# A change to a kernel

A Trainium2 kernel in raw Bass. Each change is traced through the code before it is run; then its result is given, and at the end why.

## The inputs

The reference program's inputs, by name, type and shape:

~~~text
x: float32 [128, 64, 128]
ctx_768: float32 [128, 64, 96]
g_xattn: float32 [2]
g_ffn: float32 [2]
L0_xattn_Wq: float32 [128, 512]
L0_xattn_Wk: float32 [96, 512]
L0_xattn_Wv: float32 [96, 512]
L0_xattn_Wo: float32 [512, 128]
L0_xattn_bo: float32 [128]
L0_ffn_gate_query: float32 [16, 128]
L0_ffn_log_temp: float32 []
L0_ffn_w1: float32 [16, 128, 512]
L0_ffn_b1: float32 [16, 512]
L0_ffn_w2: float32 [16, 512, 128]
L0_ffn_b2: float32 [16, 128]
L1_xattn_Wq: float32 [128, 1024]
L1_xattn_Wk: float32 [96, 1024]
L1_xattn_Wv: float32 [96, 1024]
L1_xattn_Wo: float32 [1024, 128]
L1_xattn_bo: float32 [128]
L1_ffn_Wr: float32 [128, 8]
L1_ffn_br: float32 [8]
L1_ffn_W1: float32 [8, 128, 128]
L1_ffn_b1: float32 [8, 128]
L1_ffn_W2: float32 [8, 128, 128]
L1_ffn_b2: float32 [8, 128]
~~~

## The kernel

This version passes the check below. Parts that the changes do not touch are left out, as marked.

~~~python
from contextlib import ExitStack
import concourse.bass as bass
from concourse import mybir
F32 = mybir.dt.float32
F16 = mybir.dt.float16
U32 = mybir.dt.uint32
I32 = mybir.dt.int32
ALU = mybir.AluOpType
ACT = mybir.ActivationFunctionType
AX = mybir.AxisListType
P = 128
B, N, D, DC = 128, 64, 128, 96
NT = B * N // P
DH = 64
NE, CAP, DFF = 16, 32, 512
FT = DFF // P
ITERS = 6
NE1, TOPK = 8, 2
EPS = 1e-5
class Step:
    def __init__(self, reg, mult, off):
        self.reg, self.mult, self.off = reg, mult, off
    def __add__(self, k):
        return Step(self.reg, self.mult, self.off + k)
    def __sub__(self, k):
        return self + (-k)
    def div(self, g):
        return Step(self.reg, self.mult // g, self.off // g)
    def mod(self, m):
        assert self.reg is None or self.mult % m == 0
        return self.off % m
    def inside(self, n):
        return True if self.reg is not None else 0 <= self.off < n
    def upto(self, n):
        return self if self.reg is not None or self.off <= n else Step(None, 0, n)
    def times(self, k, add=0):
        if self.reg is None:
            return self.off * k + add
        return self.reg * (self.mult * k) + (self.off * k + add)
    @property
    def value(self):
        return self.times(1)
class Counter:
    def __init__(self, handle, start):
        self.handle, self.start = handle, start
def wait(eng, sem, step, per=1, add=0):
    if isinstance(sem, Counter):
        sem, add = sem.handle, add + sem.start
    if step.reg is None and step.times(per, per + add) <= 0:
        return
    eng.wait_ge(sem, step.times(per, per + add))
def pipeline(eng, body, first, last, lo, hi, unroll):
    a = -(-lo // unroll) * unroll
    n = max(0, (hi - a) // unroll)
    b = a + n * unroll
    for j in range(first, a):
        body(Step(None, 0, j))
    if n:
        with eng.Fori(0, n) as i:
            for u in range(unroll):
                body(Step(i, unroll, a + u))
    for j in range(b, last):
        body(Step(None, 0, j))
def program(nc, I, out):
    with ExitStack() as whole:
        _build(nc, whole, I, out)
def _build(nc, whole, I, out):
    made = {}
    def sb(ctx, name, shape, dt):
        made[name] = made.get(name, 0) + 1
        return ctx.enter_context(nc.sbuf_tensor(f"{name}_{made[name]}", shape, dt))
    def ps(ctx, name, shape, dt):
        made[name] = made.get(name, 0) + 1
        return ctx.enter_context(nc.psum_tensor(f"{name}_{made[name]}", shape, dt))
    def sem(name):
        return nc.alloc_semaphore(name=name)
    class Sems:
        def __init__(self, stage):
            self.stage, self.all = stage, {}
        def __getitem__(self, name):
            if name not in self.all:
                self.all[name] = sem(f"{self.stage}_{name}")
            return self.all[name]
        def close(self):
            nc.clear_and_free_semaphores(list(self.all.values()))
            nc.all_engine_barrier()
    def load_all(eng, s, pairs):
        for to, frm in pairs:
            eng.dma_start(to, frm).then_inc(s, 16)
        return 16 * len(pairs)
    x = sb(whole, "x", [P, NT, D], F32)
    ident16 = sb(whole, "ident16", [P, P], F16)
    ident32 = sb(whole, "ident32", [P, P], F32)
    token_of_p = sb(whole, "token_of_p", [P, 1], F32)
    block_of_p = sb(whole, "block_of_p", [P, 1], F32)
    iota256 = sb(whole, "iota256", [P, 256], F16)
    eps_col = sb(whole, "eps_col", [P, 1], F32)
    zero_col = sb(whole, "zero_col", [P, 1], F32)
    gates = sb(whole, "gates", [P, 4], F32)
    tanh_g = sb(whole, "tanh_g", [P, 4], F32)
    half_g = sb(whole, "half_g", [P, 1], F32)
    stats = sb(whole, "stats", [P, NT, 6], F32)
    mean = sb(whole, "mean", [P, NT], F32)
    rstd = sb(whole, "rstd", [P, NT], F32)
    xv = I["x"].rearrange("b n d -> (b n) d").rearrange("(t p) d -> p t d", p=P)
    cv = I["ctx_768"].rearrange("b n d -> (b n) d").rearrange("(t p) d -> p t d", p=P)
    ov = out.rearrange("b n d -> (b n) d").rearrange("(t p) d -> p t d", p=P)
    def tile_of(t, tensor):
        return tensor[:, bass.ds(t.value, 1), :].rearrange("p o d -> p (o d)")
    def column_of(t, tensor):
        return tensor[:, bass.ds(t.value, 1)]
    def queue_stats(e, t):
        return e.bn_stats(tile_of(t, stats), tile_of(t, x))
    S0 = Sems("init")
    with nc.Block() as block:
        @block.sync
        def _(e):
            for c in range(0, NT, 16):
                e.dma_start(x[:, c:c + 16, :], xv[:, c:c + 16, :]).then_inc(S0[f"x{c}"], 16)
        @block.scalar
        def _(e):
            n = load_all(e, S0["gates"], [(gates[:, 0:2], I["g_xattn"].partition_broadcast(P)),
                                        (gates[:, 2:4], I["g_ffn"].partition_broadcast(P))])
            e.wait_ge(S0["gates"], n)
            e.wait_ge(S0["zero"], 1)
            e.activation(tanh_g[:], gates[:], ACT.Tanh, bias=zero_col[:]).then_inc(S0["tanh"], 1)
            e.wait_ge(S0["tanh"], 1)
            e.activation(half_g[:], tanh_g[:, 3:4], ACT.Copy, scale=1.0 / TOPK)
        @block.vector
        def _(e):
            e.memset(zero_col[:], 0.0).then_inc(S0["zero"], 1)
            e.memset(eps_col[:], EPS)
            for q in range(4):
                e.memset(block_of_p[32 * q:32 * q + 32, :], float(N * q))
            e.wait_ge(S0["iota"], 1)
            e.tensor_scalar(token_of_p[64:P, :], token_of_p[64:P, :], -float(N), None, ALU.add)
            for c in range(0, NT, 16):
                e.wait_ge(S0[f"x{c}"], 16)
                with e.Fori(0, 2) as i:
                    for u in range(8):
                        queue_stats(e, Step(i, 8, c + u))
        @block.gpsimd
        def _(e):
            e.memset(ident16[:], 0.0).then_inc(S0["id"], 1)
            e.memset(ident32[:], 0.0).then_inc(S0["id"], 1)
            e.wait_ge(S0["id"], 2)
            for m in (ident16, ident32):
                e.affine_select(out=m[:], in_=m[:], compare_op=ALU.not_equal, fill=1.0, base=0,
                                pattern=[[-1, P]], channel_multiplier=1)
            e.iota(token_of_p[:], [[0, 1]], base=0, channel_multiplier=1,
                   allow_small_or_imprecise_dtypes=True).then_inc(S0["iota"], 1)
            e.iota(iota256[:], [[1, 256]], base=0, channel_multiplier=0,
                   allow_small_or_imprecise_dtypes=True)
    def split(e_act, e_dve, s, k, raw, hi, lo):
        if e_act is not None:
            e_act.activation(hi, raw, ACT.Copy).then_inc(s["w_hi"], 1)
        if e_dve is not None:
            e_dve.wait_ge(s["w_hi"], k + 1)
            e_dve.tensor_tensor(lo, raw, hi, ALU.subtract).then_inc(s["w_lo"], 1)
    def products(pairs):
        (lh, ll), (rh, rl) = pairs
        return [(lh, rh), (lh, rl), (ll, rh)]
    def matmul3(e, to, left, right, start=True, stop=True, **flags):
        three = products((left, right))
        for n, (a, b) in enumerate(three):
            last = e.matmul(to, a, b, start=start and n == 0, stop=stop and n == 2, **flags)
        return last
    def queue_norm_vector(e, s, lnt):
        me, mo = stats[:, :, 1], stats[:, :, 4]
        e.tensor_tensor(lnt[:, 0, :], me, mo, ALU.subtract).then_inc(s["v"], 1)
        e.tensor_tensor(lnt[:, 1, :], stats[:, :, 2], stats[:, :, 5], ALU.add).then_inc(s["v"], 1)
        e.tensor_tensor(lnt[:, 2, :], me, mo, ALU.add).then_inc(s["v"], 1)
        e.wait_ge(s["v"], 3)
        e.tensor_scalar(mean[:], lnt[:, 2, :], 0.5, None, ALU.mult)
        e.scalar_tensor_tensor(lnt[:, 0, :], lnt[:, 0, :], D / 4.0, lnt[:, 0, :],
                               ALU.mult, ALU.mult).then_inc(s["v"], 1)
        e.wait_ge(s["v"], 4)
        e.tensor_tensor(lnt[:, 1, :], lnt[:, 1, :], lnt[:, 0, :], ALU.add).then_inc(s["v"], 1)
        e.wait_ge(s["sqrt"], 1)
        e.reciprocal(rstd[:], lnt[:, 2, :])
    def queue_norm_scalar(e, s, lnt):
        e.wait_ge(s["v"], 5)
        e.activation(lnt[:, 2, :], lnt[:, 1, :], ACT.Sqrt, bias=eps_col[:], scale=1.0 / D).then_inc(s["sqrt"], 1)
    def norm_statistics(tag):
        s = Sems(tag)
        with ExitStack() as c:
            lnt = sb(c, "lnt", [P, 3, NT], F32)
            with nc.Block() as block:
                @block.vector
                def _(e):
                    queue_norm_vector(e, s, lnt)
                @block.scalar
                def _(e):
                    queue_norm_scalar(e, s, lnt)
        s.close()
    def attention(tag, G, Wq, Wk, Wv, Wo, bo, gate):
        U = NT * G
        INNER = 512 * G
        s = Sems(tag)
        with ExitStack() as c:
# ... lines 201 to 215 left out
            E = sb(c, "E", [P, 2, 4, 2, N], F32)
            Ph = sb(c, "Ph", [P, 2, 2, 4, P], F16)
            PT = sb(c, "PT", [P, 2, 4, P], F16)
# ... lines 219 to 221 left out
            oT = sb(c, "oT", [P, G, 2, 4, P], F16)
            psQ = ps(c, "psQ", [P, 4, P], F32)
            psK = ps(c, "psK", [P, 4, P], F32)
            psV = ps(c, "psV", [P, 8, DH], F32)
            psS = ps(c, "psS", [P, 2, 512], F32)
            psT = ps(c, "psT", [P, 2, 4, P], F16)
            psO = ps(c, "psO", [P, 4, P], F32)
            psXY = ps(c, "psXY", [P, 512], F32)
            psX = psXY[:, 0:256].bitcast(F16).rearrange("p (k t) -> p k t", k=4)
            psY = psXY[:, 256:384]
            CT = 4
            def load_context(e, first, last):
                for t in range(first, last, CT):
                    e.dma_start(ctx32[:, t:t + CT, :], cv[:, t:t + CT, :]).then_inc(s["ctx"], 16)
                    e.wait_ge(s["ctx"], 16 * (t // CT + 1))
                    e.sem_inc(s["ctx_tiles"], CT)
            with nc.Block() as block:
# ... lines 239 to 245 left out
                def _(e):
                    load_all(e, s["w"], weights + [(bo_rep[:], bo.partition_broadcast(P))])
                    load_context(e, 0, 8)
                @block.scalar
                def _(e):
                    queue_norm_scalar(e, s, lnt)
                    e.wait_ge(s["w"], 16 * 5)
                    for k, p in enumerate(parts):
                        split(e, None, s, k, *p)
                @block.vector
                def _(e):
                    queue_norm_vector(e, s, lnt)
                    e.memset(vB[:].rearrange("p a b c d -> p (a b c d)").bitcast(U32), 0)
                    e.wait_ge(s["w"], 16 * 5)
                    e.tensor_scalar(bo_rep[:], bo_rep[:], gate, None, ALU.mult)
                    for k, p in enumerate(parts):
                        split(None, e, s, k, *p)
            def half(hp):
                return slice(64 * hp, 64 * hp + 64)
            def vblock(hl, par, hp):
                return vB[half(hp), par, hl, :, half(hp)]
            with nc.Block() as block:
                @block.sync
                def _(e):
                    load_context(e, 8, NT)
                @block.tensor
                def _(e):
                    def body(j):
                        if j.inside(U):
# ... lines 275 to 278 left out
                            for hp in range(2):
                                for b in range(2):
# ... lines 281 to 284 left out
                                    w = [wv[:, hl, 512 * g:512 * g + 512].rearrange(
                                        "p (k h d) -> p k h d", h=2, d=DH)[:, :, hp, :] for hl in range(2)]
                                    last = matmul3(e, psV[half(hp), 4 * b:4 * b + 4, :],
                                                   (cT[:, tp, 0, half(b)], cT[:, tp, 1, half(b)]), w)
                            last.then_inc(s["V"], 1)
# ... lines 290 to 306 left out
                        def project(dst, w, src, done, name):
                            g, tp = (j + 1).mod(2 * G) % G, (j + 1).mod(2 * G) // G
                            wait(e, s["xT"], (j + 1).div(G))
                            wait(e, s[done], j)
                            for pair in range(4):
                                a = 512 * g + 128 * pair
                                last = matmul3(e, dst[:, pair, :], (w[:, 0, a:a + P], w[:, 1, a:a + P]),
                                               (src[:, tp, 0, :], src[:, tp, 1, :]))
                            last.then_inc(s[name], 1)
# ... lines 316 to 349 left out
                def _(e):
                    def body(j):
                        if j.inside(U):
                            wait(e, s["V"], j)
                            wait(e, s["PV"], j - 2)
                            e.activation(vblock(0, j.mod(2), 0), psV[half(0)], ACT.Copy).then_inc(s["v_hi"], 1)
                        if (j - 1).inside(U):
                            par = (j - 1).mod(2)
# ... lines 358 to 361 left out
                        if j.inside(U):
                            e.activation(vblock(0, j.mod(2), 1), psV[half(1)], ACT.Copy).then_inc(s["v_hi"], 1)
                        if j.inside(U):
                            par = j.mod(2)
# ... lines 366 to 391 left out
                def _(e):
                    def body(j):
# ... lines 394 to 410 left out
                        if (j + 2).inside(U) and (j + 2).mod(2 * G) % G == 0:
                            t = (j + 2).div(G)
                            wait(e, s["ln"], t)
                            e.tensor_tensor(tile_of(t, x), tile_of(t, x), bo_rep[:], ALU.add).then_inc(s["bo"], 1)
                        if j.inside(U):
                            par = j.mod(2)
# ... lines 417 to 423 left out
                def _(e):
                    def body(j):
                        def value_lo(hp):
                            wait(e, s["v_hi"], j, 2, hp - 1)
                            e.tensor_tensor(vblock(1, j.mod(2), hp), psV[half(hp)], vblock(0, j.mod(2), hp),
                                            ALU.subtract).then_inc(s["v_lo"], 1)
                        if j.inside(U):
                            par = j.mod(2)
                            value_lo(0)
                            S = psS[:, :, 0:256].rearrange("p h (k l) -> p h k l", l=N)
# ... lines 434 to 441 left out
                        if ends:
# ... lines 443 to 445 left out
                            e.scalar_tensor_tensor(tile_of(t, x), psY, gate, tile_of(t, x),
                                                   ALU.mult, ALU.add).then_inc(s["res"], 1)
                        if j.inside(U):
                            value_lo(1)
# ... lines 450 to 453 left out
                        if j.inside(U):
                            wait(e, s["exp"], j)
                            e.tensor_reduce(den[:, par, :], E[:, par].rearrange("p k h l -> p (k h) l"),
                                            AX.X, ALU.add).then_inc(s["den"], 1)
                            wait(e, s["den"], j)
                            e.reciprocal(rden[:, par, :], den[:, par, :]).then_inc(s["rden"], 1)
                        if (j + 3).inside(U) and (j + 3).mod(2 * G) % G == 0:
                            t, tp = (j + 3).div(G), (j + 3).mod(2 * G) // G
                            wait(e, s["x_lo"], t - 2)
                            e.tensor_scalar(xcf[:, tp, 0:D], tile_of(t, x), column_of(t, mean), column_of(t, rstd),
                                            ALU.subtract, ALU.mult).then_inc(s["ln"], 1)
                        if (j - 1).inside(U):
                            g = (j - 1).mod(2 * G) % G
# ... lines 467 to 474 left out
        s.close()
    def expert_choice(tag, gate):
        norm_statistics(tag + "n")
        with ExitStack() as c:
            w1 = sb(c, "ew1", [P, 2, NE, DFF], F16)
            w2 = sb(c, "ew2", [P, 2, NE, FT, D], F16)
            idx16 = sb(c, "idx16", [P, NE * CAP], F16)
            gate_slot = sb(c, "gate_slot", [P, NE, 32], F32)
            tok_slot = sb(c, "tok_slot", [P, NE, 32], F32)
            b1T = sb(c, "eb1T", [P, NE * FT], F32)
            b2 = sb(c, "eb2", [64, NE, D], F16)
            select_tokens(tag + "s", w1, w2, idx16, gate_slot, tok_slot, b1T, b2)
            run_experts(tag + "e", gate, w1, w2, idx16, gate_slot, tok_slot, b1T, b2)
    def select_tokens(tag, w1, w2, idx16, gate_slot, tok_slot, b1T, b2):
        s = Sems(tag)
        with ExitStack() as c:
            lg = sb(c, "lg", [P, NE, N], F32)
            with ExitStack() as cl:
                gq32 = sb(cl, "gq32", [P, NE], F32)
                gq = sb(cl, "gq", [P, 2, NE], F16)
                LT = 4
                STEPS = NT // LT
# ... lines 497 to 499 left out
                L = sb(cl, "L", [NE, NT * P], F32)
# ... lines 501 to 504 left out
                    def _(e):
                        with nc.allow_non_contiguous_dma("a small weight, transposed once"):
                            e.dma_start(gq32[:], I["L0_ffn_gate_query"].rearrange("e d -> d e")).then_inc(s["gq"], 16)
                        wait(e, s["l"], Step(None, 0, STEPS - 1))
                        for k in range(NE):
                            e.dma_start(lg[:, k, :], L[k:k + 1].rearrange("e (b n) -> e b n", n=N))\
                             .then_inc(s["lg"], 16)
                        e.wait_ge(s["lg"], 16 * NE)
# ... lines 513 to 536 left out
                        def body(j):
                            if (j + 2).inside(STEPS):
                                par = (j + 2).mod(2)
                                wait(e, s["ln"], j + 2)
                                wait(e, s["X"], j)
                                e.activation(xn[:, par, 0], xnf[:, par], ACT.Copy).then_inc(s["x_hi"], 1)
                            if j.inside(STEPS):
                                wait(e, s["L"], j)
                                e.activation(L[:, bass.ds(j.times(LT * P), LT * P)], psL[:, j.mod(2)], ACT.Copy)\
                                 .then_inc(s["l"], 1)
                        pipeline(e, body, -2, STEPS, 2, STEPS - 2, 2)
                    @block.gpsimd
                    def _(e):
                        def body(j):
                            par = j.mod(2)
                            wait(e, s["x_hi"], j)
                            e.tensor_tensor(xn[:, par, 1], xnf[:, par], xn[:, par, 0], ALU.subtract)\
                             .then_inc(s["x_lo"], 1)
                        pipeline(e, body, 0, STEPS, 2, STEPS - 2, 2)
# ... lines 556 to 581 left out
            ROUNDS = CAP // 8
            row = sb(c, "row", [P, 4, N], F32)
# ... lines 584 to 593 left out
            with nc.Block() as block:
# ... lines 595 to 655 left out
                def _(e):
                    e.wait_ge(s["et"], 1)
                    e.reciprocal(temp[:, 2:3], temp[:, 1:2]).then_inc(s["rt"], 1)
                    e.wait_ge(s["rt"], 1)
                    e.tensor_scalar(lg[:], lg[:], temp[:, 2:3], None, ALU.mult).then_inc(s["t"], 1)
                    e.wait_ge(s["t"], 1)
                    with e.Fori(0, ITERS) as i:
                        j = Step(i, 1, 0)
                        for axis, n, tv, zv, mb in views:
# ... lines 665 to 667 left out
                            wait(e, s[f"e{axis}"], j)
                            e.tensor_reduce(total[:, 0:n], zv, AX.X, ALU.add).then_inc(s[f"s{axis}"], 1)
                            wait(e, s[f"l{axis}"], j)
                            e.tensor_tensor(m[:, 0:n], m[:, 0:n], total[:, 0:n], ALU.add).then_inc(s[f"u{axis}"], 1)
                            wait(e, s[f"u{axis}"], j)
                            e.tensor_tensor(tv, tv, mb, ALU.subtract).then_inc(s[f"t{axis}"], 1)
                            wait(e, s[f"t{axis}"], j)
                    e.wait_ge(s["aff"], 1)
                    for k0 in range(0, NE, 4):
                        for r in range(ROUNDS):
                            eight = slice(8 * r, 8 * r + 8)
                            chosen = k0 * ROUNDS + 4 * r
                            taken = k0 * (ROUNDS - 1) + 4 * r
# ... lines 681 to 698 left out
                    e.tensor_copy(gate_slot[:], psG[:])
                    e.tensor_scalar(tok_slot[:], psI[:], block_of_p[:], None, ALU.add)
                @block.tensor
                def _(e):
                    e.wait_ge(s["idx"], 1)
                    for k in range(NE):
                        for q in range(4):
                            e.matmul(psG[32 * q:32 * q + 32, k, :], vals[:, k, :], ident32[:, q::4],
                                     start=True, stop=True)
                            last = e.matmul(psI[32 * q:32 * q + 32, k, :], idx32[:, k, :], ident32[:, q::4],
                                            start=True, stop=True)
                    last.then_inc(s["slots"], 1)
        s.close()
    def run_experts(tag, gate, w1, w2, idx16, gate_slot, tok_slot, b1T, b2):
        s = Sems(tag)
        seeded = {n: Counter(s[n], 16) for n in ("xadd", "A")}
        GB = 16
        GT = GB * N // P
        ROWS = GB * CAP
        RT = ROWS // P
        NG = B // GB
        with ExitStack() as c:
            ones = sb(c, "ones", [64, P], F16)
            xnf = sb(c, "xnfe", [P, 2, D], F32)
            xn = sb(c, "xne", [P, 2, 2, D], F16)
            pick = sb(c, "pick", [P, 2, P], F16)
            sel = sb(c, "sel", [P, 2, NE * CAP], F16)
            xg = sb(c, "xg", [P, 2, 2 * NE, ROWS], F16)
            g32 = sb(c, "g32", [P, FT, ROWS], F32)
            h = sb(c, "h", [P, 2, 2, FT, ROWS], F16)
            put = sb(c, "put", [P, RT, 256], F16)
            eo32 = sb(c, "eo32", [P, RT, D], F32)
            eo = sb(c, "eo", [P, 2, RT, D], F16)
            psH = ps(c, "psH", [P, 4, 512], F32)
            psE = ps(c, "psE", [P, RT, D], F32)
            psA = ps(c, "psA", [P, GT, D], F32)
            psR = ps(c, "psR", [P, 512], F32)
            with nc.Block() as block:
                @block.sync
                def _(e):
                    for n in seeded.values():
                        e.sem_inc(n.handle, n.start)
                @block.vector
                def _(e):
                    e.memset(ones[:], 1.0)
            class At:
                def __init__(self, G, e, i=None):
                    self.G, self.e, self.i = G, e, i
                    self.par = e % 2
                    self.fixed = isinstance(G, int)
                    base = 0 if self.fixed else G * NE
                    if i is not None:
                        base = base + i * 4
                    reg = None if isinstance(base, int) else base
                    self.j = Step(reg, 0 if reg is None else 1, e + (G * NE if self.fixed else 0))
                    base = 0 if self.fixed else G * GT
                    if i is not None:
                        base = base + i * 2
                    reg = None if isinstance(base, int) else base
                    self.k, self.bp = (e + 1) // 2, (e + 1) % 2
                    self.t = Step(reg, 0 if reg is None else 1, GT + self.k + (G * GT if self.fixed else 0))
                def has(self, off):
                    return not self.fixed or 0 <= NE * self.G + self.e + off < NE * NG
                def has_tile(self, off):
                    return not self.fixed or GT * (self.G + 1) + self.k + off < NT
                def expert(self, off):
                    return (self.e + off) % NE if self.i is None else self.i * 4 + (self.e + off)
                def group(self, off):
                    return self.G + (self.e + off) // NE if self.i is None else self.G
                def rows(self, hl, off):
                    return xg[:, hl, bass.ds((self.group(off) & 1) * NE + self.expert(off), 1), :]\
                        .rearrange("p o r -> p (o r)")
            def gathered(parity, hl, batch):
                return xg[:, hl, bass.ds(parity * NE, NE), bass.ds(batch * CAP, CAP)]
            def rows_of(at):
                k = at.k if at.i is None else at.i * 2 + at.k
                parity = (at.G + 1 + (at.k // GT if at.i is None else 0)) & 1
                return [gathered(parity, hl, (k % GT if at.i is None else k) * 2 + at.bp) for hl in range(2)]
            def all_steps(eng, body, after_group):
                def group(G):
                    for k in (1, 2):
                        body(At(G, k))
                    fours = (NE - 4) // 4 - (isinstance(G, int) and G == NG - 2)
                    with eng.Fori(0, fours) as i:
                        for u in range(4):
                            body(At(G, 3 + u, i))
                    for k in range(3 + 4 * fours, NE + 1):
                        body(At(G, k))
                    after_group(G)
                for k in (-1, 0):
                    body(At(0, k))
                with eng.Fori(0, NG - 2) as G:
                    group(G)
                for G in (NG - 2, NG - 1):
                    group(G)
            with nc.Block() as block:
                @block.tensor
                def _(e):
                    def batch_rows(t, par):
                        e.matmul(psR[:], pick[:, par, :], idx16[:], start=True, stop=True).then_inc(s["R"], 1)
                    def take(t, par, bp, hl, to):
                        q = slice(64 * bp, 64 * bp + 64)
                        e.matmul(to, xn[q, par, hl, :], sel[q, par, :], start=True, stop=True).then_inc(s["g"], 1)
                    for k in range(GT + 1):
                        t = Step(None, 0, k)
                        wait(e, s["pick"], t)
                        wait(e, s["sel"], t - 1)
                        batch_rows(t, k % 2)
                        if k < GT:
                            wait(e, s["sel"], t)
                            wait(e, s["x_lo"], t)
                            wait(e, s["g_hi"], t - 1, 2)
                            wait(e, s["g_lo"], t - 1, 2)
                            for bp in range(2):
                                for hl in range(2):
                                    take(t, k % 2, bp, hl, psH[:, 2 * bp + hl, :])
                    def body(a):
                        j, par = a.j, a.par
                        tpar = a.k % 2
                        if a.has(1):
                            if a.e % NE == NE - 1:
                                t = Step(a.t.reg, a.t.mult, a.t.off - 1)
                                wait(e, s["g_hi"], t, 2)
                                wait(e, s["g_lo"], t, 2)
                            for ft in range(FT):
                                if ft == 2 and a.has_tile(0):
                                    if a.bp == 0:
                                        wait(e, s["sel"], a.t)
                                        wait(e, s["x_lo"], a.t)
                                    else:
                                        wait(e, s["g_lo"], a.t, 2, -1)
                                    take(a.t, tpar, a.bp, 0, psR[:])
                                wait(e, s["gelu"], j, FT, ft + 1 - FT)
                                last = matmul3(e, psH[:, ft, :],
                                               [w1[:, hl, bass.ds(a.expert(1), 1), ft * P:ft * P + P]
                                                .rearrange("p o f -> p (o f)") for hl in range(2)],
                                               [a.rows(hl, 1) for hl in range(2)])
                                last.then_inc(s["H"], 1)
                        if a.has(0):
                            wait(e, s["h_lo"], j, 2)
                            wait(e, s["gated"], j - 1)
                            e.matmul(psE[:], ones[:], b2[:, bass.ds(a.expert(0), 1), :].broadcast_to([64, RT, D]),
                                     start=True, stop=False, skip_group_check=True)
                        for r in range(RT):
                            if r == RT // 2 and a.has_tile(0):
                                wait(e, s["g_hi"], a.t, 2, a.bp - 1)
                                take(a.t, tpar, a.bp, 1, psR[:])
                            if a.has(0):
                                for ft in range(FT):
                                    last = matmul3(e, psE[:, r, :],
                                                   [h[:, par, hl, ft, r * P:r * P + P] for hl in range(2)],
                                                   [w2[:, hl, bass.ds(a.expert(0), 1), ft, :]
                                                    .rearrange("p o f -> p (o f)") for hl in range(2)],
                                                   False, ft == FT - 1, skip_group_check=True)
                        if a.has(0):
                            last.then_inc(s["E"], 1)
                        if a.bp == 1 and a.has_tile(1):
                            wait(e, s["pick"], a.t + 1)
                            wait(e, s["g_lo"], a.t, 2)
                            batch_rows(a.t + 1, 1 - tpar)
                        if a.has(-1):
                            wait(e, s["put"], j - 1, RT)
                            wait(e, s["eo_lo"], j - 1)
                            if a.e == 1 and a.i is None:
                                wait(e, seeded["xadd"], Step(None, 0, a.G - 1) if a.fixed else
                                     Step(a.G, 1, -1))
                            for r in range(RT):
                                for q in range(2):
                                    for hl in range(2):
                                        b = 2 * r + q
                                        last = e.matmul(psA[:, b, :], put[:, r, q * P:q * P + P], eo[:, hl, r, :],
                                                        start=a.e == 1 and b % 4 == 0 and hl == 0,
                                                        stop=a.e == NE and hl == 1, skip_group_check=True)
                            last.then_inc(s["A"], 1)
                    all_steps(e, body, lambda G: None)
                @block.scalar
                def _(e):
                    for k in range(GT + 1):
                        t = Step(None, 0, k)
                        wait(e, s["ln"], t)
                        wait(e, s["g"], t - 2, 4)
                        e.activation(xn[:, k % 2, 0], xnf[:, k % 2], ACT.Copy).then_inc(s["x_hi"], 1)
                        if k < GT:
                            for bp in range(2):
                                wait(e, s["g"], t, 4, 2 * bp + 1 - 3)
                                e.activation(gathered(0, 1, 2 * k + bp),
                                             psH[:, 2 * bp + 1, :].rearrange("p (e c) -> p e c", c=CAP), ACT.Copy)\
                                 .then_inc(s["g_lo"], 1)
                    def body(a):
                        j, par = a.j, a.par
                        def others():
                            if a.has(-1):
                                wait(e, s["gated"], j - 1)
                                wait(e, seeded["A"], j - 2)
                                e.activation(eo[:, 0], eo32[:], ACT.Copy).then_inc(s["eo_hi"], 1)
                            if a.has_tile(0):
                                wait(e, s["g"], a.t, 4, 2 * a.bp + 1 - 3)
                                e.activation(rows_of(a)[1], psR[:].rearrange("p (e c) -> p e c", c=CAP), ACT.Copy)\
                                 .then_inc(s["g_lo"], 1)
                            if a.bp == 1 and a.has_tile(1):
                                tpar = (a.k + 1) % 2
                                wait(e, s["ln"], a.t + 1)
                                wait(e, s["g"], a.t - 1, 4)
                                e.activation(xn[:, tpar, 0], xnf[:, tpar], ACT.Copy).then_inc(s["x_hi"], 1)
                        for ft in range(FT):
                            if ft == 2:
                                others()
                            if a.has(1):
# ... lines 907 to 909 left out
                                e.activation(g32[:, ft, :], psH[:, ft, :], ACT.Gelu_apprx_tanh,
                                             bias=b1T[:, bass.ds(a.expert(1) * FT + ft, 1)]).then_inc(s["gelu"], 1)
                                if ft % 2 == 1:
                                    wait(e, s["gelu"], j + 1, FT, ft + 1 - FT)
# ... lines 914 to 918 left out
                def _(e):
                    def queue_tile(t, par):
                        wait(e, s["R"], t - 2)
                        e.tensor_copy(pick[:, par].rearrange("p (b n) -> p b n", n=N),
                                      ident16[:, bass.ds(t.times(2), 2)].unsqueeze(2)
                                      .broadcast_to([P, 2, N])).then_inc(s["pick"], 1)
                        wait(e, s["x_lo"], t - 2)
                        e.tensor_scalar(xnf[:, par], tile_of(t, x), column_of(t, mean), column_of(t, rstd),
                                        ALU.subtract, ALU.mult).then_inc(s["ln"], 1)
                    def split_tile(t, par):
                        wait(e, s["x_hi"], t)
                        e.tensor_tensor(xn[:, par, 1], xnf[:, par], xn[:, par, 0], ALU.subtract)\
                         .then_inc(s["x_lo"], 1)
                    def select(t, par):
                        wait(e, s["R"], t)
                        wait(e, s["g"], t - 2, 4)
                        e.tensor_scalar(sel[:, par, :], psR[:], token_of_p[:], None, ALU.is_equal)\
                         .then_inc(s["sel"], 1)
                    def gather_hi(t, bp, to, frm):
                        wait(e, s["g"], t, 4, 2 * bp - 3)
                        e.tensor_copy(to, frm.rearrange("p (e c) -> p e c", c=CAP)).then_inc(s["g_hi"], 1)
                    queue_tile(Step(None, 0, 0), 0)
                    for k in range(GT + 1):
                        t = Step(None, 0, k)
                        split_tile(t, k % 2)
                        select(t, k % 2)
                        if k < GT:
                            queue_tile(t + 1, 1 - k % 2)
                            for bp in range(2):
                                gather_hi(t, bp, gathered(0, 0, 2 * k + bp), psH[:, 2 * bp, :])
                    def body(a):
                        j, par = a.j, a.par
                        next_tile = a.bp == 1 and a.has_tile(1)
                        if a.has(-1):
                            wait(e, seeded["A"], j - 2)
                            for r in range(RT):
                                e.tensor_scalar(put[:, r, :], iota256[:],
                                                tok_slot[:, bass.ds(a.expert(-1), 1),
                                                         bass.ds(a.group(-1) * RT + r, 1)]
                                                .rearrange("p o r -> p (o r)"),
                                                None, ALU.is_equal).then_inc(s["put"], 1)
                        if a.has_tile(0):
                            gather_hi(a.t, a.bp, rows_of(a)[0], psR[:])
                        if next_tile:
                            queue_tile(a.t + 1, (a.k + 1) % 2)
                        if a.has(-1):
                            wait(e, s["eo_hi"], j - 1)
                            e.tensor_tensor(eo[:, 1], eo32[:], eo[:, 0], ALU.subtract)\
                             .then_inc(s["eo_lo"], 1)
                        if next_tile:
                            split_tile(a.t + 1, (a.k + 1) % 2)
                        for q in range(2):
                            if a.has(1):
                                wait(e, s["h_hi"], j + 1, 2, q - 1)
                                wait(e, s["E"], j - 1)
                                e.tensor_tensor(h[:, 1 - par, 1, 2 * q:2 * q + 2, :], g32[:, 2 * q:2 * q + 2, :],
                                                h[:, 1 - par, 0, 2 * q:2 * q + 2, :], ALU.subtract)\
                                 .then_inc(s["h_lo"], 1)
                            if q == 0 and next_tile:
                                select(a.t + 1, (a.k + 1) % 2)
                        if a.has(0):
                            wait(e, s["E"], j)
                            wait(e, s["eo_lo"], j - 1)
                            g4 = gate_slot[:, bass.ds(a.expert(0), 1), bass.ds(a.group(0) * RT, RT)]\
                                .rearrange("p o r -> p (o r)")
                            e.tensor_tensor(eo32[:], psE[:], g4.unsqueeze(2).broadcast_to([P, RT, D]),
                                            ALU.mult).then_inc(s["gated"], 1)
                    def residual(G):
                        wait(e, seeded["A"], At(G, NE - 1).j)
                        for q in range(2):
                            xs = x[:, bass.ds(G * GT + 4 * q, 4), :]
                            last = e.scalar_tensor_tensor(xs, psA[:, 4 * q:4 * q + 4, :], gate, xs, ALU.mult, ALU.add)
                        last.then_inc(s["xadd"], 1)
                        wait(e, seeded["xadd"], Step(None, 0, G) if isinstance(G, int) else Step(G, 1, 0))
                        for k in range(GT):
                            queue_stats(e, Step(None, 0, G * GT + k) if isinstance(G, int) else Step(G, GT, k))
                    all_steps(e, body, residual)
        s.close()
    def routed(tag, so):
        norm_statistics(tag + "n")
        s = Sems(tag)
        with ExitStack() as c:
            w1 = sb(c, "rw1", [P, 2, NE1, D], F16)
            w2 = sb(c, "rw2", [P, 2, NE1, D], F16)
            b1s = sb(c, "b1s", [P, B, TOPK], F32)
            b2s = sb(c, "b2s", [P, B], F32)
            erow = sb(c, "erow", [1, B * TOPK], U32)
            with ExitStack() as cr:
                raw = sb(cr, "rraw", [P, 2, NE1, D], F32)
                wr32 = sb(cr, "wr32", [P, NE1], F32)
                wr = sb(cr, "wr", [P, 2, NE1], F16)
                br = sb(cr, "br", [P, NE1], F32)
                b12 = sb(cr, "b12", [NE1, 2, D], F32)
                x0 = sb(cr, "x0", [P, D], F32)
                st = sb(cr, "st", [P, 6], F32)
                mv = sb(cr, "mv", [P, 2], F32)
                sd = sb(cr, "sd", [P, 2], F32)
                xn0 = sb(cr, "xn0", [P, D], F32)
                xh0 = sb(cr, "xh0", [P, 2, D], F16)
# ... lines 1018 to 1022 left out
                at = sb(cr, "at", [P, TOPK], U32)
                oh = sb(cr, "oh", [P, TOPK, NE1], F32)
                i8 = sb(cr, "i8", [P, NE1], F32)
                ohT = sb(cr, "ohT", [NE1, TOPK, B], F32)
                psX0 = ps(cr, "psX0", [P, 2, P], F16)
                psC = ps(cr, "psC", [P, 512], F32)
                psB = ps(cr, "psB", [P, 512], F32)
                dram = nc.dram_tensor("choices", [B, TOPK], U32)
                with nc.Block() as block:
                    @block.sync
                    def _(e):
                        load_all(e, s["w"], [(raw[:, 0], I["L1_ffn_W1"].rearrange("e d f -> d e f")),
                                             (raw[:, 1], I["L1_ffn_W2"].rearrange("e d f -> d e f"))])
                        load_all(e, s["c"], [(wr32[:], I["L1_ffn_Wr"]), (br[:], I["L1_ffn_br"].partition_broadcast(P)),
                                             (b12[:, 0], I["L1_ffn_b1"]), (b12[:, 1], I["L1_ffn_b2"])])
                        load_all(e, s["x0"], [(x0[bp::2, :], x[64 * bp:64 * bp + 1, :, :]) for bp in range(2)])
                        e.wait_ge(s["at"], 1)
                        e.dma_start(dram.ap(), at[:]).then_inc(s["choices"], 16)
                        e.wait_ge(s["choices"], 16)
                        e.dma_start(erow[:], dram.ap().rearrange("b k -> (b k)").unsqueeze(0)).then_inc(s["erow"], 16)
                        e.wait_ge(s["erow"], 16)
                    @block.gpsimd
                    def _(e):
                        e.iota(i8[:], [[1, NE1]], base=0, channel_multiplier=0,
                               allow_small_or_imprecise_dtypes=True).then_inc(s["i8"], 1)
                    parts = [(wr32[:], wr[:, 0], wr[:, 1]), (xn0[:], xh0[:, 0], xh0[:, 1]),
                             (raw[:, 0], w1[:, 0], w1[:, 1]), (raw[:, 1], w2[:, 0], w2[:, 1])]
                    @block.scalar
                    def _(e):
                        e.wait_ge(s["var"], 1)
                        e.activation(sd[:, 0:1], mv[:, 1:2], ACT.Sqrt, bias=eps_col[:]).then_inc(s["sd"], 1)
                        e.wait_ge(s["c"], 64)
                        split(e, None, s, 0, *parts[0])
                        e.wait_ge(s["ln0"], 1)
                        split(e, None, s, 1, *parts[1])
                        e.wait_ge(s["w"], 32)
                        split(e, None, s, 2, *parts[2])
                        split(e, None, s, 3, *parts[3])
                    @block.vector
                    def _(e):
# ... lines 1063 to 1068 left out
                        e.wait_ge(s["rs"], 1)
                        e.tensor_scalar(xn0[:], x0[:], mv[:, 0:1], sd[:, 1:2], ALU.subtract, ALU.mult)\
                         .then_inc(s["ln0"], 1)
                        split(None, e, s, 0, *parts[0])
# ... lines 1073 to 1075 left out
                        e.wait_ge(s["C"], 1)
                        e.tensor_tensor(sc[:], psC[:, 0:NE1], br[:], ALU.add).then_inc(s["sc"], 1)
                        e.wait_ge(s["sc"], 1)
                        e.max(best[:], sc[:]).then_inc(s["best"], 1)
# ... lines 1080 to 1083 left out
                        e.wait_ge(s["bf"], 1)
                        e.tensor_scalar(at[:], bf[:, 0:TOPK], float(D), None, ALU.mult).then_inc(s["at"], 1)
                        e.wait_ge(s["i8"], 1)
                        for k in range(TOPK):
# ... lines 1088 to 1099 left out
                    def _(e):
# ... lines 1101 to 1107 left out
                        for k in range(TOPK):
                            last = e.matmul(psB[0:NE1, k * B:k * B + B], oh[:, k, :], ident32[:], start=True, stop=True)
                        last.then_inc(s["ohP"], 1)
                        e.wait_ge(s["ohT"], 1)
                        e.matmul(psC[:, 0:TOPK * B], b12[:, 0, :], ohT[:].rearrange("p k b -> p (k b)"),
                                 start=True, stop=True)
                        for k in range(TOPK):
                            last = e.matmul(psC[:, TOPK * B:TOPK * B + B], b12[:, 1, :], ohT[:, k, :],
                                            start=k == 0, stop=k == TOPK - 1)
                        last.then_inc(s["bP"], 1)
            TS = 2
            BK = 2 * TS * TOPK
            STEPS = NT // TS
# ... lines 1121 to 1132 left out
            with nc.Block() as block:
                @block.tensor
                def _(e):
                    def experts(j):
                        return nc.values_load_multi_w_load_instructions(
                            erow[0:1, bass.ds(j.times(BK), BK)], engines=(mybir.EngineType.PE,),
                            min_val=0, max_val=(NE1 - 1) * D,
                            skip_runtime_bounds_check_because="D times an index of 8 columns that MaxIndex gave")[1]
# ... lines 1141 to 1198 left out
                def _(e):
                    def body(j):
                        if (j - 2).inside(STEPS):
# ... lines 1202 to 1204 left out
                            e.tensor_tensor(y32[:, par], psO[:, par, 0:2 * TS, :],
                                            b2s[:, bass.ds((j - 2).times(2 * TS), 2 * TS)].unsqueeze(2)
                                            .broadcast_to([P, 2 * TS, N]), ALU.add).then_inc(s["y"], 1)
                        if (j - 1).inside(STEPS):
                            par = (j - 1).mod(2)
# ... lines 1210 to 1220 left out
                        if j.inside(STEPS):
# ... lines 1222 to 1224 left out
                            e.tensor_tensor(a32[:], psH[:, j.mod(2)], bias.unsqueeze(2).broadcast_to([P, BK, N]),
                                            ALU.add).then_inc(s["bias"], 1)
                        if (j - 3).inside(STEPS):
                            t = j - 3
                            wait(e, s["Z"], t)
                            xs = x[:, bass.ds(t.times(TS), TS), :]
                            e.scalar_tensor_tensor(xs, psZ[:, t.mod(2), 0:TS, :], half_g[:], xs,
                                                   ALU.mult, ALU.add).then_inc(s["res"], 1)
                        if (j + 3).inside(STEPS):
                            par = (j + 3).mod(2)
# ... lines 1235 to 1242 left out
                def _(e):
                    for k in range(0, NT, 8):
                        e.wait_ge(s["res"], (k + 8) // TS)
                        e.dma_start(ov[:, k:k + 8, :], x[:, k:k + 8, :]).then_inc(so, 16)
                    e.wait_ge(so, 16 * NT // 8)
# ... lines 1248 to 1255 left out
_OUTS = [((B, N, D), "float32")]
def kernel(**inputs):
# ... lines 1258 to 1263 left out
    for name, a in inputs.items():
# ... lines 1265 to 1268 left out
        args[name] = nc.dram_tensor(f"in_{name}_dram", a.shape, _mybir.dt.from_np(a.dtype), kind="ExternalInput").ap()
    shape, dtype = _OUTS[0]
    o = nc.dram_tensor("out_0_dram", shape, _mybir.dt.from_np(_np.dtype(dtype)), kind="ExternalOutput").ap()
# ... lines 1272 to 1275 left out
~~~

## The check

Each version is built for the chip and then run in the instruction-level simulator with its race detector on. The run must end, and the outputs must be finite and agree with the reference within bounds. A version can fail by a data race, a semaphore race, a deadlock, NaN or inf, wrong values, a read of memory that it has not written, or a refusal by the build. The simulator fills memory that was never written with NaN and refuses most reads of bytes that still belong to an earlier tile.

## Change 1, to the kernel above

~~~diff
--- before.py
+++ after.py
@@ -93,7 +93,7 @@
     ident32 = sb(whole, "ident32", [P, P], F32)
     token_of_p = sb(whole, "token_of_p", [P, 1], F32)
     block_of_p = sb(whole, "block_of_p", [P, 1], F32)
-    iota256 = sb(whole, "iota256", [P, 256], F16)
+    iota = sb(whole, "iota", [P, P], F16)
     eps_col = sb(whole, "eps_col", [P, 1], F32)
     zero_col = sb(whole, "zero_col", [P, 1], F32)
     gates = sb(whole, "gates", [P, 4], F32)
@@ -131,7 +131,7 @@
             e.memset(zero_col[:], 0.0).then_inc(S0["zero"], 1)
             e.memset(eps_col[:], EPS)
             for q in range(4):
-                e.memset(block_of_p[32 * q:32 * q + 32, :], float(N * q))
+                e.memset(block_of_p[32 * q:32 * q + 32, :], float(N * (q % 2)))
             e.wait_ge(S0["iota"], 1)
             e.tensor_scalar(token_of_p[64:P, :], token_of_p[64:P, :], -float(N), None, ALU.add)
             for c in range(0, NT, 16):
@@ -149,7 +149,7 @@
                                 pattern=[[-1, P]], channel_multiplier=1)
             e.iota(token_of_p[:], [[0, 1]], base=0, channel_multiplier=1,
                    allow_small_or_imprecise_dtypes=True).then_inc(S0["iota"], 1)
-            e.iota(iota256[:], [[1, 256]], base=0, channel_multiplier=0,
+            e.iota(iota[:], [[1, P]], base=0, channel_multiplier=0,
                    allow_small_or_imprecise_dtypes=True)
     def split(e_act, e_dve, s, k, raw, hi, lo):
         if e_act is not None:
@@ -726,7 +726,7 @@
             xg = sb(c, "xg", [P, 2, 2 * NE, ROWS], F16)
             g32 = sb(c, "g32", [P, FT, ROWS], F32)
             h = sb(c, "h", [P, 2, 2, FT, ROWS], F16)
-            put = sb(c, "put", [P, RT, 256], F16)
+            put = sb(c, "put", [P, RT, P], F16)
             eo32 = sb(c, "eo32", [P, RT, D], F32)
             eo = sb(c, "eo", [P, 2, RT, D], F16)
             psH = ps(c, "psH", [P, 4, 512], F32)
@@ -862,13 +862,15 @@
                             if a.e == 1 and a.i is None:
                                 wait(e, seeded["xadd"], Step(None, 0, a.G - 1) if a.fixed else
                                      Step(a.G, 1, -1))
-                            for r in range(RT):
+                            for r in range(RT // 2):
                                 for q in range(2):
                                     for hl in range(2):
-                                        b = 2 * r + q
-                                        last = e.matmul(psA[:, b, :], put[:, r, q * P:q * P + P], eo[:, hl, r, :],
-                                                        start=a.e == 1 and b % 4 == 0 and hl == 0,
-                                                        stop=a.e == NE and hl == 1, skip_group_check=True)
+                                        for rt, half in ((r, q), (r + RT // 2, 1 - q)):
+                                            rows = slice(64 * half, 64 * half + 64)
+                                            last = e.matmul(psA[:, 2 * rt + half, :], put[rows, rt, :],
+                                                            eo[rows, hl, rt, :],
+                                                            start=a.e == 1 and r == q == hl == 0,
+                                                            stop=a.e == NE and hl == 1, skip_group_check=True)
                             last.then_inc(s["A"], 1)
                     all_steps(e, body, lambda G: None)
                 @block.scalar
@@ -952,7 +954,7 @@
                         if a.has(-1):
                             wait(e, seeded["A"], j - 2)
                             for r in range(RT):
-                                e.tensor_scalar(put[:, r, :], iota256[:],
+                                e.tensor_scalar(put[:, r, :], iota[:],
                                                 tok_slot[:, bass.ds(a.expert(-1), 1),
                                                          bass.ds(a.group(-1) * RT + r, 1)]
                                                 .rearrange("p o r -> p (o r)"),
~~~

### Trace

1. The hunks in order.
   - `iota256` [P,256] F16 becomes `iota` [P,128] F16.
   - `block_of_p` goes from `N*q` to `N*(q % 2)`.
   - The GpSimd `e.iota` fills [[1, P]] instead of [[1, 256]].
   - `put` shrinks from [P,4,256] to [P,4,128] F16.
   - The psA matmuls change from K=128 to K=64 on row halves, in a new order with new start flags.
   - The VectorE build of `put` reads `iota`.
   - No semaphore or count is altered, and space only shrinks.

2. What does a `tok_slot` value mean now? `psI[32q:32q+32, k, :]` comes from `idx32[:, k, :]` against `ident32[:, q::4]`. So partition 32q+c, column n, holds slot c of batch 4n+q. The idx values are per-batch positions 0..63, since `sel` compares `idx16` with `token_of_p`, which is folded to 0..63. The old value was idx+64q in 0..255. The new one is idx, idx+64, idx, idx+64 for q=0..3, in 0..127. `iota` holds 0..127, exact in F16, so every slot matches exactly one column.

3. Do the halves send rows to the right tiles? Constants: ROWS=512, RT=4, GT=8. Token tile 2rt+half of the group holds batches 4rt+2half and 4rt+2half+1.
   - Half 0 is partitions 0..63, q=0,1, batches 4rt and 4rt+1. Their values 0..63 and 64..127 are positions inside tile 2rt.
   - Half 1 is partitions 64..127, q=2,3, batches 4rt+2 and 4rt+3, for tile 2rt+1.

   Previously, the rows of the other half had only zeros in the 128 columns used. Dropping them changes no sum.

4. Are all (rt, half, hl) covered once? The loops are r in 0,1; q in 0,1; hl in 0,1.
   - r=0,q=0: (rt0,half0)→tile 0, (rt2,half1)→tile 5.
   - r=0,q=1: (rt0,half1)→tile 1, (rt2,half0)→tile 4.
   - r=1,q=0: (rt1,half0)→tile 2, (rt3,half1)→tile 7.
   - r=1,q=1: (rt1,half1)→tile 3, (rt3,half0)→tile 6.

   Each pair appears for hl 0 and 1. That is 16 matmuls, as before, over eight distinct tiles.

5. Do the start flags clear a live sum? psA is 8*128*4 = 4096 bytes, two banks: tiles 0..3 in bank 0, tiles 4..7 in bank 1. The chained test `r == q == hl == 0` holds only when all three are 0. At a.e==1 it marks tile 0 (bank 0) and tile 5 (bank 1), each the first matmul issued in its bank. The Trainium skill's page "PSUM — Partial Sum Buffer" says such a flag clears the bits of the whole bank over the written quadrants, and that later unflagged matmuls overwrite where the bit is clear. Output is on all 128 partitions, so all four quadrants clear. Tiles 1..4, 6 and 7 then overwrite at hl=0 and add at hl=1. Experts at a.e=2..16 have no start and add. A flag left on tile 4 would have come after tile 5 and wiped its bits; the new condition does not do that.

6. Does the flag also fire inside the `Fori` over i? Those bodies use `At(G, 3 + u, i)`, with e from 3 to 6. Only the explicit k=1 body has e==1, and it handles `expert(-1)` = 0. The k=16 body handles expert 15, where `stop` is set on hl==1 for each tile. For the group Fori, k=1 also runs once per group, so each group restarts.

7. K=64 matmuls on partitions 0..63 and 64..127 are different row tiles and may run together. Can two of them write one bank at once? The PSUM page warns that this raises a collision. With T0/T1 as row halves, the issue order is:
   - q=0: T0/bank0, T1/bank1, T0/bank0, T1/bank1
   - q=1: T1/bank0, T0/bank1, T1/bank0, T0/bank1
   - r=1 repeats the pattern.

   Neighbours inside each pair always use different banks. At the q boundary, T1/bank0 follows T1/bank1 on the same rows, so it cannot stream until that one has. The T0/bank0 matmul was issued before that T1/bank1. The page "TensorE: Matmul & The Clock Gate" says matmuls start and end in program order, so T0/bank0 has ended by then. The next T0/bank1 starts no earlier than T1/bank0, hence after the T1/bank1 stream. From q=1 to the next r the boundary is T0/bank1 then T0/bank0, the mirror case. The remaining exposure is the short drain tail at these boundaries, for which no printed wait exists; equal N=128 streams keep them in succession.

8. What about the edges of the block of 16? Before it, in steady state, come psE, psR or psH matmuls in other banks. In the last body (G=7, e=16), `has(1)` and `has(0)` are false, since 112+16 = 128 is not below 128. The preceding psA matmul is then the previous body's T0/bank1. The waits on `put` and `eo_lo` for j-1 stand between, and the first new one is T0/bank0, on the same rows.

9. Is the completion increment still sound? `last` is the final matmul, tile 6 with hl=1. The same TensorE page states that a single increment on the last-issued matmul is sound even across row tiles. `residual` waits on `seeded["A"]`, and the next group's e==1 waits on `xadd` before its start matmuls. Both lines are unchanged, so psA is neither read early nor overwritten early.

10. Are `put` and `eo` ordered? VectorE waits `A` at j-2, then increments `put` RT=4 times; PE waits `put` at j-1 per RT and `eo_lo` at j-1. Each matmul reads a subset of those bytes.

11. Operands: lhsT `put[rows, rt, :]` is [64,128] F16, rhs `eo[rows, hl, rt, :]` is [64,128] F16, and both start at partition 0 or 64. Output is [128,128] F32, 512 bytes inside one bank. The VectorE op has [P,128] in and out with a [P,1] F32 scalar.

12. Names: `iota` is a tensor in `_build`'s scope, while `e.iota` is an attribute and `S0["iota"]` a key, so nothing clashes. `half` and `rows` are locals of `body` in `run_experts`; the function `half` lives in `attention`. The fill of `iota` is in the init Block, long before `run_experts`. A use of `iota256` or `block_of_p` in unprinted lines cannot be checked here; every printed use is converted or consistent.

13. Weighing: mapping, coverage, bank flags and counts all agree. The riskiest new access is the pair of row tiles sharing psA's banks. It is closed by `for rt, half in ((r, q), (r + RT // 2, 1 - q))`, which keeps concurrent neighbours in different banks, with `r == q == hl == 0` flagging only the first in each. The forecast is a pass.

Verdict before the run: it passes the check (chance of passing: 90 in 100).

### Result

The version failed with a data race.

~~~text
PsumBankConflict: PSUM bank conflict (core 0): PE WRITE(psA_1) and the earlier PE WRITE(psA_1) both use PSUM bank 5, partitions 0-31, and nothing orders them: the earlier instruction is PE instruction #6889 and engine PE is only synchronized with PE instructions through #6830. PSUM collision: two Tensor Engine matmuls from different row tiles (stationary operands at SBUF partitions 0 and 64, tiling mode 64x128) write the same PSUM bank quadrant (partitions 0-127 and 0-127) without ordering. The PE array runs different row tiles of one tiling mode concurrently; on trn2 this is NRT error 1004 (PSUM_COLLISION) at 4 or more fp32 columns per matmul and silently wrong sums at 1-2 columns.
Prior Instruction I-4595 :  PE Matmult out=[dt.float32@psA_1_set:[[1024, 128], [1, 128]]] in=[dt.float16@eo_1_set+512:[[1024, 64], [1, 128]], dt.float16@put_1_set:[[512, 64], [1, 128]]] start_tensor_calc=False stop_tensor_calc=False tile_size=(64, 128) tile_position=(0, 0) 
Current Instruction I-4597 :  PE Matmult out=[dt.float32@psA_1_set+128:[[1024, 128], [1, 128]]] in=[dt.float16@eo_1_set+65536:[[1024, 64], [1, 128]], dt.float16@put_1_set+32768:[[512, 64], [1, 128]]] start_tensor_calc=False stop_tensor_calc=False tile_size=(64, 128) tile_position=(64, 0) 
~~~

## Trying a fix

Step 7 names this q boundary, then discounts it: I-4595 is tile 0 at (0, 0), I-4597 tile 1 at (64, 0), both in bank 5, PE synchronized only through #6830. The `half` loop puts both row tiles into each bank; a repair must give each row tile its own.

~~~diff
--- before.py
+++ after.py
@@ -863,13 +863,12 @@
                                 wait(e, seeded["xadd"], Step(None, 0, a.G - 1) if a.fixed else
                                      Step(a.G, 1, -1))
-                            for r in range(RT // 2):
-                                for q in range(2):
-                                    for hl in range(2):
-                                        for rt, half in ((r, q), (r + RT // 2, 1 - q)):
-                                            rows = slice(64 * half, 64 * half + 64)
-                                            last = e.matmul(psA[:, 2 * rt + half, :], put[rows, rt, :],
-                                                            eo[rows, hl, rt, :],
-                                                            start=a.e == 1 and r == q == hl == 0,
-                                                            stop=a.e == NE and hl == 1, skip_group_check=True)
+                            for r in range(RT):
+                                for hl in range(2):
+                                    for half in range(2):
+                                        rows = slice(64 * half, 64 * half + 64)
+                                        last = e.matmul(psA[:, RT * half + r, :], put[rows, r, :],
+                                                        eo[rows, hl, r, :],
+                                                        start=a.e == 1 and r == hl == 0,
+                                                        stop=a.e == NE and hl == 1, skip_group_check=True)
                             last.then_inc(s["A"], 1)
                     all_steps(e, body, lambda G: None)
@@ -988,7 +987,7 @@
                     def residual(G):
                         wait(e, seeded["A"], At(G, NE - 1).j)
-                        for q in range(2):
-                            xs = x[:, bass.ds(G * GT + 4 * q, 4), :]
-                            last = e.scalar_tensor_tensor(xs, psA[:, 4 * q:4 * q + 4, :], gate, xs, ALU.mult, ALU.add)
+                        for r in range(RT):
+                            xs = x[:, bass.ds(G * GT + 2 * r, 2), :]
+                            last = e.scalar_tensor_tensor(xs, psA[:, r::RT, :], gate, xs, ALU.mult, ALU.add)
                         last.then_inc(s["xadd"], 1)
                         wait(e, seeded["xadd"], Step(None, 0, G) if isinstance(G, int) else Step(G, 1, 0))
~~~

Partitions 0-63 now write only psA tiles 0-3 and partitions 64-127 only tiles 4-7, one bank each. Each bank's first matmul alone carries the start flag. The residual reads `psA[:, r::RT, :]`, tiles r and r+4, for token tiles 2r and 2r+1. Space and semaphore counts stay. The new risk is the stepped read across two banks, or a race beyond this point; both look small. Chance of passing: 88 in 100.

The patched version passed the check.

The run confirms that the residual's stepped read and the new tile order pass the check; the version was not run on a chip. The patch cures the fault: row half 0 writes psA tiles 0 to 3 and row half 1 tiles 4 to 7, with no added wait. The 64-row matmuls and the narrow `put` stay. The residual now takes four VectorE instructions per group, where it took two, and each of the four reads both banks. Giving each row tile its own bank is not the only repair, as the text before the patch has it: a semaphore wait on the earlier row tile's matmul before the other row tile writes that bank would order the pair too.

## Why change 1 failed

The rule that decides the case is in the message and on the Trainium skill's page "PSUM — Partial Sum Buffer": software must order writes from different row tiles of one tiling mode to one bank and quadrant. Before the change each psA matmul read all 128 partitions of `put` and `eo`, so no second row tile existed and queue order was enough.

The page measures a real collision (1004) for overlapping row tiles, and the pair's order rests on no semaphore. Whether the pair, one matmul apart, overlaps in silicon is not run and stays unclear.

The trace in hindsight. Step 7 went wrong. It listed the exact boundary, then closed it with "so T0/bank0 has ended by then", which does not follow, and with "hence after the T1/bank1 stream", which speaks of the stream and leaves out the drain into PSUM. Ends in program order mean that T0/bank0 ends no later than T1/bank1 ends. They do not mean that it ends before the next matmul starts. The TensorE page says a matmul's drain overlaps the next one's fill, and that different row tiles run concurrently. The boundary from q=1 to the next r, which the step passes as "the mirror case", has the same fault: T0/bank0 comes one matmul after T1/bank0 with no wait between them.

The step even admitted a drain tail "for which no printed wait exists", and step 13 still called the bank assignment closed by the pair tuple. Expanding the loop across the change of `q`, and asking for a wait between the two row halves on one bank, would have shown the fault before the run.

Step 8 compared only the previous body's last matmul, T0/bank1. For the first new one, T0/bank0, the one that matters is T1/bank0 just before it. Its conclusion still holds: `eo_lo` follows `eo_hi`, which follows `wait(e, seeded["A"], j - 2)`, and that covers the previous body's psA batch.

To carry over. When a matmul is split into row halves, list the (row tile, bank, quadrants) sequence across every loop boundary, and require that each quadrant of a bank is written by one row tile only or that a wait that covers the earlier matmul, or an explicit drain, separates the two. In-order completion of matmuls does not show that an earlier one finished before a later one began.
